# A change to a kernel

A Trainium2 kernel in raw Bass. Each change is traced through the code before it is run; then its result is given, and at the end why.

## The inputs

From the reference program:

~~~python
kernel_name = 'mk_early_fusion_d1_tok_img768_r4_aaea8b'
~~~

The reference program's inputs, by name, type and shape:

~~~text
x: float32 [8, 3, 96, 96]
txt: float32 [8, 128, 192]
L0_tok_proj_w: float32 [192, 768]
L0_tok_proj_b: float32 [192]
L0_tok_pos_embed: float32 [1, 36, 192]
L0_attn_e: float32 [2, 512, 192]
L0_attn_p: float32 [2, 512, 192]
L0_attn_ln_w: float32 [192]
L0_attn_W_qk: float32 [12, 192]
L0_attn_W_o: float32 [192, 2304]
L0_attn_wte: float32 [50257, 192]
L0_ffn_ln_w: float32 [192]
L0_ffn_w_router: float32 [192, 16]
L0_ffn_wi: float32 [16, 192, 768]
L0_ffn_wo: float32 [16, 768, 192]
~~~

## The kernel

This version passes the check below. Parts that the changes do not touch are left out, as marked.

~~~python
import numpy as np
import concourse.bass as bass
from concourse import mybir
from contextlib import ExitStack
NBATCH, SEQ, EMB, HEADS = 8, 164, 192, 12
IMG = 36
EF = 2 * IMG
SA = 128
SB = SEQ - SA
EC = 96
E0, E1 = 128, EMB - 128
HB = 3
NG = HEADS // HB
WCH = HEADS + HEADS // 2
NBT = 3
BP = NBATCH * SB // NBT
SLOTS = NBATCH + NBT
EXP, FF, CAP, T = 16, 768, 64, 112
FC = FF // 128
TOK = NBATCH * SEQ
MAXB = EXP + (TOK - EXP) // T
NSLOT = 4
VOCAB = 50257
WR = 14
WCHUNKS = VOCAB // 128 // WR
WTAIL = VOCAB - 128 * WR * WCHUNKS
WBUF = 4
WPLAIN = 6
XBUF = NSLOT
XROWS = (MAXB + 1) * T
ZB = 4
DIV = -(-(1 << 20) // T)
assert (TOK + T) * DIV < 1 << 24 and (TOK + T) * (DIV * T - (1 << 20)) < 1 << 20 and (MAXB + 1) % ZB == 0
D_X, D_BASE, D_RP, D_ROW, DW = 0, EMB, 2 * EMB, 2 * EMB + 1, 2 * EMB + 2
BIG = 1 << 20
C_ID, C_MA, C_MB, C_NA, C_NB, C_NBP = 0, 128, 256, 256 + SEQ, 257 + SEQ, 258 + SEQ
NCST = C_NBP + NBT
C_EM, C_ROW, C_BI = 0, EXP, EXP + SLOTS
C_MAT = C_BI + 1
PAIRS = [(i, b) for i in range(NBT) for b in range(NBATCH) if b * SB < (i + 1) * BP and (b + 1) * SB > i * BP]
M_TRI, M_BB, M_BX, M_BA = 0, 1, 4, 6
NMAT = M_BA + len(PAIRS)
NCST2 = C_MAT + NMAT * 128
NEG = -1e30
ORD = [0, 1, 2, 3, 4, 5, NBATCH, NBATCH + 1, 6, 7, NBATCH + 2]
KA = [ORD.index(b) for b in range(NBATCH)]
KB = [ORD.index(NBATCH + i) for i in range(NBT)]
GROUPS = [(0, 9), (9, 10), (10, 11)]
STAGE = [(0, 9), (9, SLOTS)]
def program(nc, patches, projw, projb, pos, txtA, txtB, txtBp, wqk, lnw, lnc, wte, wo_attn,
            flnw, wrt, wi, wo, cst_d, cst2_d, out):
    f32, f32r, bf16, i32 = mybir.dt.float32, mybir.dt.float32r, mybir.dt.bfloat16, mybir.dt.int32
    ALU, ACT = mybir.AluOpType, mybir.ActivationFunctionType
    X = mybir.AxisListType.X
    ds = bass.ds
    xd = nc.dram_tensor("dispatched", (XROWS + 3 * T, DW), f32).ap()
    ctx = ExitStack()
    with ctx:
        def sb(name, shape, dt=f32):
            return ctx.enter_context(nc.sbuf_tensor(name, shape, dt))
        def pb(name):
            return ctx.enter_context(nc.psum_tensor(name, [128, 512], f32))
        def sem(name):
            return ctx.enter_context(nc.semaphore(name))
# ... lines 65 to 70 left out
        H = sb("H", [128, SLOTS, EMB])
# ... lines 72 to 80 left out
        VW = E0 + 3 * E1
# ... lines 82 to 86 left out
        PA, PB = sb("PA", [128, HEADS, SA]), sb("PB", [HB * SB, NG, SEQ])
        PTA = [sb(f"PTA{x}", [128, HEADS, SA], f32r) for x in "HL"]
# ... lines 89 to 93 left out
        WIN, WON = 2 * FC * 128, FC * EMB
# ... lines 95 to 101 left out
        WSC = EMB // (NBATCH - 2)
# ... lines 103 to 150 left out
        cst_in, cst2_in, mat_in, pat_in, txt_in, hb_in, pos_in, w_in, late_in, wo_in = (sem(n) for n in
            ("cst_in", "cst2_in", "mat_in", "pat_in", "txt_in", "hb_in", "pos_in", "w_in", "late_in", "wo_in"))
        wte_in = [sem(f"wte_in{i}") for i in range(WBUF)]
        wte_first = [sem(f"wte_first{i}") for i in range(WBUF)]
        plain_in, plain_used = sem("plain_in"), sem("plain_used")
        wtail_in, wte_added, dve_step, pool_step = (sem(n) for n in ("wtail_in", "wte_added", "dve_step", "pool_step"))
# ... lines 157 to 185 left out
        def is0(b):
            return isinstance(b, int) and b == 0
        def slot_loads(s):
            return 16 * len(range(s + WBUF, WCHUNKS - WPLAIN, WBUF))
        def count_blocks(eng):
            eng.wait_ge(tab_ready, 1)
            return eng.value_load(nbI[0:1, 0:1], min_val=EXP, max_val=MAXB)
        def for_blocks(eng, nb, step):
            for q in range(XBUF):
                step(0, q)
            with eng.Fori(1, EXP // XBUF) as i:
                for q in range(XBUF):
                    step(i, q)
            with eng.If(EXP < nb):
                with eng.Fori(EXP // XBUF, (MAXB + XBUF - 1) // XBUF) as i:
                    for q in range(XBUF):
                        with eng.If(i * XBUF + q < nb):
                            step(i, q)
        def rows(eng, b, q):
            eng.dma_start(xb[q], xd[ds(b * T, T), :]).then_inc(x_in[q], 16)
        JBANK = (bO[0], bO[1], bO[0])
        def pt_round(q, x, bank):
            if q < 3:
                return PTA[x][:, 4 * q:4 * q + 4, :], bank[:, 0:4 * SA].rearrange("p (h s) -> p h s", h=4)
            if q == 3:
                return PTB0[x][:, :, :], bank[:, 0:HEADS * SB].rearrange("p (h s) -> p h s", h=HEADS)
            return PTB1[x][0:SB, :, :], bank[0:SB, 0:HEADS * SB].rearrange("p (h s) -> p h s", h=HEADS)
        def o_round(b, g):
            if g < 3:
                return oTA[:, 4 * g:4 * g + 4, :], bO[g % 2][:, 0:4 * SA].rearrange("p (h s) -> p h s", h=4)
            return oTB[:, 0:HEADS, ds(b * SB, SB)], bO[1][:, 0:HEADS * SB].rearrange("p (h s) -> p h s", h=HEADS)
        def e_round(b, g):
            if g < 3:
                return oTA[:, HEADS + 2 * g:HEADS + 2 * g + 2, :], bE[:, 0:2 * SA].rearrange("p (h s) -> p h s", h=2)
            return oTB[:, HEADS:WCH, ds(b * SB, SB)], bE[:, 0:6 * SB].rearrange("p (h s) -> p h s", h=6)
        wv = wte[0:128 * WR * WCHUNKS, :].rearrange("(p c r) e -> p c (r e)", p=128, c=WCHUNKS)
        block = ctx.enter_context(nc.Block())
        SPR = 5
        TPB = 6
        LAST = NBATCH - 1
        BANK = (1, 0, 0, 1, 0)
        def t_before(b, q):
            if q == "z":
                return TPB * b + 3
            return TPB * b + 1 + q + (q >= 2 and not (isinstance(b, int) and b == LAST))
        @block.sync
        def _(sp):
            def plain_loads(sp):
                sp.wait_ge(tok_ready, 5)
                for n in range(WPLAIN):
                    if n:
                        sp.wait_ge(plain_used, 4 * n)
                    sp.dma_start(plain, wv[:, WCHUNKS - WPLAIN + n, :]).then_inc(plain_in, 16)
            for part, arrived in ((slice(0, 3), pat_in), (slice(3, 6), pat2_in)):
                sp.dma_start(pw_sb[:, part, :], projw[:, part, :]).then_inc(arrived, 16)
                sp.dma_start(pat_sb[:, part, :], patches[:, part, :]).then_inc(arrived, 16)
            for p0, p1 in ((IMG, 116), (116, 128)):
                sp.dma_start(H[p0:p1, 0:NBATCH, :], txtA[p0 - IMG:p1 - IMG]).then_inc(txt_in, 16)
            sp.dma_start(H[0:BP, NBATCH:SLOTS, :], txtBp).then_inc(late_in, 16)
            sp.wait_ge(cst_in, 16)
            sp.wait_ge(hb_in, 16)
            sp.wait_ge(pos_in, 32)
            sp.wait_ge(w_in, 32)
            sp.wait_ge(txt_in, 32)
            for s in range(2):
                sp.dma_start(wchunk[s], wv[:, s, :]).then_inc(wte_first[s], 16)
            sp.dma_start(wo_sb[:, :, :], wo_attn).then_inc(wo_in, 16)
            for s in range(2, WBUF):
                sp.dma_start(wchunk[s], wv[:, s, :]).then_inc(wte_first[s], 16)
            sp.dma_start(cst2[:], cst2_d[:, 0:C_MAT]).then_inc(cst2_in, 16)
            sp.dma_start(wtail[:], wte[VOCAB - WTAIL:VOCAB, :]).then_inc(wtail_in, 16)
            plain_loads(sp)
            sp.dma_start(mat32, cst2_d[:, C_MAT:NCST2]).then_inc(mat_in, 16)
            for s in range(WBUF):
                sp.wait_ge(wte_in[s], slot_loads(s))
            sp.wait_ge(zero_ready, 1)
            for n in range(XROWS // (ZB * T)):
                sp.dma_start(xd[n * ZB * T:(n + 1) * ZB * T, :].rearrange("(p n) e -> p n e", n=ZB),
                             zeros[0:T, :].unsqueeze(1).to_broadcast([T, ZB, DW])).then_inc(zero_done, 16)
            def weights(e, q):
                sp.dma_start(wi_sb[q], wi[ds(e, 1)].rearrange("x p k c m -> (x p) k c m")).then_inc(wi_in[q], 16)
                sp.dma_start(wo_x[q], wo[ds(e, 1)].rearrange("x p c e -> (x p) c e")).then_inc(wox_in[q], 16)
            sp.wait_ge(acc_ready, 1)
            for q in range(NSLOT):
                weights(q, q)
            sp.wait_ge(scattered, 16 * SLOTS)
            for q in range(XBUF - 1):
                rows(sp, q, q)
            nb = count_blocks(sp)
            def block_loads(i, q, extra):
                b = i * XBUF + q
                if extra:
                    with sp.If(b + NSLOT < nb):
                        e = sp.value_load(beI[0:1, ds(b + NSLOT - EXP, 1)], min_val=0, max_val=EXP - 1)
                        sp.wait_ge(y_sum, b + 1)
                        weights(e, q)
                else:
                    sp.wait_ge(y_sum, b + 1)
                    weights(b + NSLOT, q)
            for q in range(XBUF):
                block_loads(0, q, False)
            with sp.Fori(1, EXP // XBUF - 1) as i:
                for q in range(XBUF):
                    block_loads(i, q, False)
            for q in range(XBUF - 1):
                block_loads(EXP // XBUF - 1, q, True)
            with sp.If(EXP < nb):
                block_loads(EXP // XBUF - 1, XBUF - 1, True)
                with sp.Fori(EXP // XBUF, (MAXB + XBUF - 1) // XBUF) as i:
                    for q in range(XBUF):
                        with sp.If(i * XBUF + q + 1 < nb):
                            block_loads(i, q, True)
            sp.wait_ge(y_out[0], (nb + 1) // 2 * 16)
            sp.sem_inc(even_stored, 1)
            sp.wait_ge(y_out[1], nb // 2 * 16)
            sp.sem_inc(odd_stored, 1)
            sp.wait_ge(drop_out, 16 * SLOTS)
        @block.gpsimd
        def _(pool):
            nc.gpsimd.memset(mhalf[:], -0.5).then_inc(pool_step, 1)
            nc.gpsimd.memset(oh[:, :, :], 0.0).then_inc(ohz_ready, 1)
            nc.gpsimd.memset(kp[:, :, :], 0.0).then_inc(ohz_ready, 1)
            for v in vB:
                nc.gpsimd.memset(v[:, :].bitcast(f32), 0.0).then_inc(vz_ready, 1)
            nc.gpsimd.memset(zB[:, :], 0.0).then_inc(vz_ready, 1)
            for t in PTB1:
                nc.gpsimd.memset(t[:, :, :].rearrange("p h s -> p (h s)").bitcast(f32), 0.0).then_inc(vz_ready, 1)
            for v in vA:
                for c in (E0, E0 + 2 * E1):
                    nc.gpsimd.memset(v[:, c:c + E1].bitcast(f32), 0.0).then_inc(vz_ready, 1)
            nc.gpsimd.memset(zeros[:], 0.0).then_inc(pool_step, 1)
            pool.wait_ge(pool_step, 2)
            nc.gpsimd.memset(zeros[:, D_ROW:D_ROW + 1], float(BIG)).then_inc(zero_ready, 1)
            def rsqrt(y, x, k):
                pool.wait_ge(var_ready, k)
                nc.gpsimd.tensor_tensor(y, x, mhalf[0:y.shape[0], 0:x.shape[1] * x.shape[2]].rearrange("p (a b) -> p a b", a=2),
                                        ALU.pow).then_inc(pow_ready, 1)
            for b in range(2):
                rsqrt(rstd[:, :, b:b + 1], nmr[:, :, b:b + 1], b + 1)
            def weigh(b, n, ks, gs=range(4)):
                pool.wait_ge(t_used, n)
                for g in gs:
                    hs, ss, dst = (slice(4 * g, 4 * g + 4), slice(0, SA), AwA) if g < 3 else (slice(0, HEADS), slice(SA, SEQ), AwB)
                    for k in ks:
                        o = dst[:, k, hs, :]
                        nc.gpsimd.tensor_tensor(o, zT[:, k, ss].unsqueeze(1).to_broadcast(list(o.shape)),
                                                w2[:, k, hs].unsqueeze(2).to_broadcast(list(o.shape)),
                                                ALU.mult).then_inc(aw_ready, 1)
            def add_wte(c):
                s, before = c % WBUF, c // WBUF
                if before == 1:
                    pool.wait_ge(wte_first[s], 16)
                else:
                    pool.wait_ge(wte_in[s], 16 * (before - 1))
                pool.dma_start(wchunk[s], wv[:, c, :], accum_op=ALU.add,
                               max_dma_last_dim=WR * EMB * 4 // 2).then_inc(wte_in[s], 16)
            def normalise(b, rounds=range(SPR)):
                for r in rounds:
                    pool.wait_ge(rn_ready, SPR * b + r + 1)
                    if r < 3:
                        t, q = PA[:, 4 * r:4 * r + 4, :], rn[:, 4 * r:4 * r + 4]
                    else:
                        q0 = 2 * (r - 3)
                        t, q = PB[:, q0:q0 + 2, :], rn[0:HB * SB, 12 + q0:14 + q0]
                    nc.gpsimd.tensor_tensor(t, t, q.unsqueeze(2).to_broadcast(list(t.shape)), ALU.mult).then_inc(p_ready, 1)
            pool.wait_ge(w2_ready, 1)
            weigh(0, 1, (1,))
            normalise(0, range(3))
            def iteration(b, c=None):
                normalise(b, range(3, SPR))
                n = t_before(b, "z") + 1
                weigh(b + 1, n, (0, 1), (0, 1))
                if c is not None:
                    add_wte(c)
                weigh(b + 1, n, (0, 1), (2,))
                normalise(b + 1, (0,))
                if is0(b):
                    rsqrt(rstd[:, :, 2:NBATCH], nmr[:, :, 2:NBATCH], 3)
                if c is not None:
                    add_wte(c + 1)
                normalise(b + 1, (1,))
                weigh(b + 1, n, (0, 1), (3,))
                if c is not None:
                    add_wte(c + 2)
                normalise(b + 1, (2,))
            def ffn_rsqrt(g):
                k0, k1 = GROUPS[g]
                rsqrt(rsq[:, :, k0:k1], var[:, :, k0:k1], 4 + g)
            for b in range(NBATCH - 2):
                iteration(b, WBUF + 3 * b)
            iteration(NBATCH - 2)
            normalise(LAST, range(3, SPR))
            ffn_rsqrt(0)
            def scatter(j):
                n = 128 if ORD[j] < NBATCH else BP
                nc.gpsimd.indirect_dma_start(out=xd[:, :], out_offset=bass.IndirectOffsetOnAxis(ap=posI[0:n, j:j + 1], axis=0),
                                             in_=pay[0:n, j, :], in_offset=None, bounds_check=XROWS - 1,
                                             oob_is_err=False).then_inc(scattered, 16)
            def to_out(rows, idx, s):
                nc.gpsimd.indirect_dma_start(out=out[:, :], out_offset=bass.IndirectOffsetOnAxis(ap=idx, axis=0),
                                             in_=rows, in_offset=None, bounds_check=TOK - 1, oob_is_err=False).then_inc(s, 16)
            pool.wait_ge(zero_done, 16 * (XROWS // (ZB * T)))
            n0 = STAGE[0][1]
            pool.wait_ge(pos_ready, 1)
            pool.wait_ge(rp_ready, 1)
            for j in range(n0):
                pool.wait_ge(cen_ready, j + 1)
                pool.wait_ge(base_ready, j + 1)
                scatter(j)
                if j == 0:
                    ffn_rsqrt(1)
                elif j == 4:
                    ffn_rsqrt(2)
            pool.wait_ge(pos_ready, 2)
            pool.wait_ge(rp_ready, 2)
            for j in range(n0, SLOTS):
                pool.wait_ge(cen_ready, j + 1)
                pool.wait_ge(base_ready, j + 1)
                scatter(j)
            nb = count_blocks(pool)
            def block_step(i, q):
                pool.wait_ge(y_ready, i * XBUF + q + 1)
                pool.sem_inc(pool_seq, 1)
                to_out(ysb[q % 2], yrow[q % 2][:, 0:1], y_out[q % 2])
            def drops(j):
                if j == 0:
                    pool.wait_ge(drop_ready, 1)
                n = 128 if ORD[j] < NBATCH else BP
                to_out(drow[0:n, ORD[j], :], dropI[0:n, j:j + 1], drop_out)
            for b in range(EXP):
                block_step(b // XBUF, b % XBUF)
                if 2 <= b < 2 + SLOTS:
                    drops(b - 2)
            with pool.If(EXP < nb):
                with pool.Fori(EXP // XBUF, (MAXB + XBUF - 1) // XBUF) as i:
                    for q in range(XBUF):
                        with pool.If(i * XBUF + q < nb):
                            block_step(i, q)
        @block.scalar
        def _(act):
            act.dma_start(cst[:], cst_d).then_inc(cst_in, 16)
            for dst, src in ((w2[:], wqk), (ln96[:], lnw)):
                act.dma_start(dst, src).then_inc(w_in, 16)
            for dst, src in ((posb, pos), (pbb, projb)):
                act.dma_start(dst, src).then_inc(pos_in, 16)
            act.dma_start(hB[:], txtB).then_inc(hb_in, 16)
            act.wait_ge(cst_in, 16)
            nc.scalar.activation(idb[:], ident, ACT.Copy).then_inc(bf_ready, 1)
            nc.scalar.activation(maskA[:], cst[:, C_MA:C_MA + SA], ACT.Copy).then_inc(bf_ready, 1)
            nc.scalar.activation(maskB[:], cst[:, C_MB:C_MB + SEQ], ACT.Copy).then_inc(bf_ready, 1)
            act.wait_ge(pat2_in, 32)
            for dst, src in ((lncol[:], lnc), (flnb[:], flnw), (wr_sb[:], wrt)):
                act.dma_start(dst, src).then_inc(late_in, 16)
            with nc.allow_non_contiguous_dma(reason="one column of 192 weights"):
                act.dma_start(flc[:], flnw[0:1, :].rearrange("o (k p) -> p (o k)", k=2)).then_inc(late_in, 16)
            def emb_copy(k):
                act.wait_ge(emb_ready, k + 1)
                nc.scalar.activation(embT[:, k, EF:NBATCH * IMG], bO[k][0:EC, EF:NBATCH * IMG], ACT.Copy).then_inc(embT_ready, 1)
            emb_copy(0)
            def zt_copy(n, par):
                act.wait_ge(t_ready, n)
                nc.scalar.activation(zT[:, :, :], bT[par][0:EC, 0:2 * SEQ].rearrange("p (k s) -> p k s", k=2),
                                     ACT.Copy).then_inc(t_used, 1)
            def values(b):
                act.wait_ge(z_ready, 2 * (b + 1))
                if not is0(b):
                    act.wait_ge(e_ready, 4 * b)
                for v, z, n in ((vA, zA, 128), (vB, zB, SB)):
                    nc.scalar.activation(v[0][0:n, 0:E0], z[0:n, 0:E0], ACT.Copy)
                    nc.scalar.activation(v[0][0:n, E0 + E1:E0 + 2 * E1], z[0:n, E0:EMB], ACT.Copy).then_inc(v_ready, 1)
            def exps(b, rounds):
                for r in rounds:
                    act.wait_ge(max_ready, SPR * b + r + 1)
                    bank = bS[r % 2]
                    if r < 3:
                        for j in range(4):
                            h = 4 * r + j
                            last = nc.scalar.activation(PA[:, h, :], bank[:, j * SA:(j + 1) * SA], ACT.Exp,
                                                        bias=negmax[:, h:h + 1], accum_out=lsum[:, h:h + 1])
                    else:
                        for j in range(2):
                            q = 2 * (r - 3) + j
                            last = nc.scalar.activation(PB[:, q, :], bank[0:HB * SB, j * SEQ:(j + 1) * SEQ], ACT.Exp,
                                                        bias=negmax[0:HB * SB, 12 + q:13 + q],
                                                        accum_out=lsum[0:HB * SB, 12 + q:13 + q])
                    last.then_inc(exp_ready, 1)
            def t_copy(b, q):
                act.wait_ge(t_ready, t_before(b, q) + 1)
                dst, src = pt_round(q, 0, bT[BANK[q]])
                nc.scalar.activation(dst, src, ACT.Copy).then_inc(t_used, 1)
            def o_copy(b, g):
                act.wait_ge(o_ready, 4 * b + g + 1)
                dst, src = o_round(b, g)
                nc.scalar.activation(dst, src, ACT.Copy, scale=lncol[:, 0:1]).then_inc(o_used, 1)
            def iteration(b, more=True):
                t_copy(b, 0)
                t_copy(b, 1)
                exps(b, range(3, SPR))
                if more:
                    zt_copy(t_before(b, "z") + 1, 1)
                o_copy(b, 0)
                t_copy(b, 2)
                o_copy(b, 1)
                o_copy(b, 2)
                if more:
                    exps(b + 1, (0,))
                t_copy(b, 3)
                t_copy(b, 4)
                if more:
                    exps(b + 1, (1,))
                o_copy(b, 3)
                if more:
                    values(b + 1)
                    exps(b + 1, (2,))
            zt_copy(1, 0)
            act.wait_ge(w2_ready, 1)
            act.wait_ge(t_used, 1)
            for h in range(HEADS):
                last = nc.scalar.activation(AwA[:, 0, h, :], zT[:, 0, 0:SA], ACT.Copy, scale=w2[:, 0, h:h + 1])
                if h % 4 == 3:
                    last.then_inc(aw0_ready, 1)
                if h == 3:
                    emb_copy(1)
            act.wait_ge(vz_ready, 9)
            values(0)
            exps(0, range(3))
            act.wait_ge(late_in, 16 * 5)
            iteration(0)
            with act.Fori(1, LAST - 1) as b:
                iteration(b)
            def bases(g, k0=None, k1=None):
                act.wait_ge(basepar_ready, g + 1)
                lo, hi = GROUPS[g]
                for k in range(lo if k0 is None else k0, hi if k1 is None else k1):
                    nc.scalar.activation(norm[:, k, :], H[:, ORD[k], :], ACT.Identity, bias=nmc[:, k:k + 1],
                                         scale=rsq[:, 1, k:k + 1]).then_inc(cen_ready, 1)
                    nc.scalar.activation(base[:, k, :], H[:, ORD[k], :], ACT.Identity, bias=nmb[:, k:k + 1],
                                         scale=rsq1[:, k:k + 1]).then_inc(base_ready, 1)
            def nt_copy(n):
                act.wait_ge(nT_sum, n + 1)
                j0, k = n // 2 * 4, n % 2
                nc.scalar.activation(nT[:, k, j0 * 128:(j0 + 4) * 128], bO[0][0:EC, 0:512], ACT.Copy).then_inc(nT_ready, 1)
            def nt_slot(done, j, bank):
                act.wait_ge(nT_sum, done)
                nc.scalar.activation(nT[:, :, j * 128:(j + 1) * 128], bank[0:EC, 0:256].rearrange("p (k n) -> p k n", k=2),
                                     ACT.Copy).then_inc(nT_ready, 1)
            def lx_exp():
                k0, k1 = STAGE[0]
                act.wait_ge(le_ready, 2)
                nc.scalar.activation(lx[:, k0:k1, :], lg[:, k0:k1, :], ACT.Exp).then_inc(lx_ready, 1)
            def slot_exp(k):
                act.wait_ge(le_ready, 3)
                act.wait_ge(basepar_ready, 1 + k - GROUPS[0][1] + 1)
                nc.scalar.activation(lx[:, k, :], lg[:, k, :], ACT.Exp, scale=rsq[:, 1, k:k + 1],
                                     accum_out=lsm[:, k:k + 1]).then_inc(lx_ready, 1)
# ... lines 541 to 583 left out
            def hidden(b):
                act.wait_ge(h0_sum, b + 1)
                nc.scalar.activation(hT[:, 0:4, :], bO[0][:, 0:4 * T].rearrange("p (c n) -> p c n", c=4), ACT.Relu).then_inc(h0_ready, 1)
            def block_step(i, q):
                b = i * XBUF + q
                hidden(b)
                if not (is0(i) and q == 0):
                    act.wait_ge(y_ready, b)
                rows(act, b + XBUF - 1, (q + XBUF - 1) % XBUF)
            LASTI = EXP // XBUF - 1
# ... lines 594 to 611 left out
        def _(dve):
            chain = [0]
            def link(ins):
                chain[0] += 1
                ins.then_inc(dve_step, 1)
                dve.wait_ge(dve_step, chain[0])
            def newton(x, y, t):
                link(nc.vector.tensor_tensor(t, y, y, ALU.mult))
                link(nc.vector.scalar_tensor_tensor(t, t, -0.5, x, ALU.mult, ALU.mult))
                link(nc.vector.scalar_tensor_tensor(y, t, 1.5, y, ALU.add, ALU.mult))
# ... lines 622 to 626 left out
            def add_patches(j):
                dve.wait_ge(tok_ready, j + 1)
                b, m = (j, 1) if j < 2 else (2 * (j - 1), 2)
                bank = (bT[0], bT[1], bE, bJ, bO[1])[j]
                nc.vector.tensor_tensor(H[0:IMG, b:b + m, :],
                                        bank[0:IMG, 0:m * EMB].rearrange("p (b e) -> p b e", b=m),
                                        posb.unsqueeze(1).to_broadcast([IMG, m, EMB]), ALU.add).then_inc(tok_added, 1)
                dve.wait_ge(tok_added, j + 1)
# ... lines 635 to 642 left out
            def row_sums(b0, b1):
                for b in range(b0, b1):
                    last = nc.vector.bn_stats(st6[:, 0, b, :], H[:, b, :])
                link(last)
            def variances(b0, b1):
                for b in range(b0, b1):
                    last = nc.vector.bn_aggr(mv[:, 0, b, :], st6[:, 0, b, :])
                link(last)
                nc.vector.tensor_scalar(nmr[:, :, b0:b1], mv[:, :, b0:b1, 1], 1.0 + eps, eps * eps, ALU.mult, ALU.add).then_inc(var_ready, 1)
            def factors(b0, b1, k):
                x, y, t = nmr[:, :, b0:b1], rstd[:, :, b0:b1], nwz[:, :, b0:b1]
                dve.wait_ge(pow_ready, k)
                newton(x, y, t)
                link(nc.vector.scalar_tensor_tensor(x, mv[:, :, b0:b1, 0], -1.0, y, ALU.mult, ALU.mult))
# ... lines 657 to 663 left out
            link(nc.vector.tensor_tensor(w2[:, :, :], w2[:, :, :], w2[:, :, :], ALU.mult))
            nc.vector.tensor_scalar(w2[:, :, :], w2[:, :, :], float(EMB) ** -0.5, None, ALU.mult).then_inc(w2_ready, 1)
            factors(0, 1, 1)
            def z(b):
                nc.vector.tensor_scalar(zA[:, :], H[:, ds(b, 1), :].rearrange("p b e -> p (b e)"), rstd[:, 0, ds(b, 1)],
                                        nmr[:, 0, ds(b, 1)], ALU.mult, ALU.add).then_inc(z_ready, 1)
                nc.vector.tensor_scalar(zB[0:SB, :], hB[:, ds(b, 1), :].rearrange("p b e -> p (b e)"), rstd[0:SB, 1, ds(b, 1)],
                                        nmr[0:SB, 1, ds(b, 1)], ALU.mult, ALU.add).then_inc(z_ready, 1)
            def row_max(b, r):
                dve.wait_ge(score_ready, SPR * b + r + 1)
                if r < 3:
                    nc.vector.tensor_reduce(negmax[:, 4 * r:4 * r + 4], bS[r % 2][:, :].rearrange("p (h s) -> p h s", h=4),
                                            X, ALU.max, negate=True).then_inc(max_ready, 1)
                else:
                    q = 12 + 2 * (r - 3)
                    nc.vector.tensor_reduce(negmax[0:HB * SB, q:q + 2], bS[r % 2][0:HB * SB, 0:2 * SEQ].rearrange("p (h s) -> p h s", h=2),
                                            X, ALU.max, negate=True).then_inc(max_ready, 1)
            def row_factor(b, r):
                dve.wait_ge(exp_ready, SPR * b + r + 1)
                n, q0, q1, c = (128, 4 * r, 4 * r + 4, C_NA) if r < 3 else (HB * SB, 6 + 2 * r, 8 + 2 * r, C_NB)
                nc.vector.reciprocal(rinv[0:n, q0:q1], lsum[0:n, q0:q1]).then_inc(rinv_ready, 1)
                dve.wait_ge(rinv_ready, SPR * b + r + 1)
                nc.vector.tensor_scalar(rn[0:n, q0:q1], rinv[0:n, q0:q1], cst[0:n, c:c + 1], None, ALU.mult).then_inc(rn_ready, 1)
            def t_low(b, q):
                dve.wait_ge(t_used, t_before(b, q) + 1)
                dst, src = pt_round(q, 1, bT[BANK[q]])
                nc.vector.tensor_tensor(dst, src, pt_round(q, 0, bT[0])[0], ALU.subtract).then_inc(tl_used, 1)
            def e_copy(b, g):
                dve.wait_ge(e_ready, 4 * b + g + 1)
                dst, src = e_round(b, g)
                nc.vector.tensor_scalar(dst, src, lncol[:, 1:2], None, ALU.mult).then_inc(e_used, 1)
            def value_low(b):
                dve.wait_ge(v_ready, 2 * (b + 1))
                for v, z, n in ((vA, zA, 128), (vB, zB, SB)):
                    nc.vector.tensor_tensor(v[1][0:n, 0:E0], z[0:n, 0:E0], v[0][0:n, 0:E0], ALU.subtract)
                    part = slice(E0 + E1, E0 + 2 * E1)
                    nc.vector.tensor_tensor(v[1][0:n, part], z[0:n, E0:EMB], v[0][0:n, part], ALU.subtract).then_inc(vl_ready, 1)
                dve.wait_ge(vl_ready, 2 * (b + 1))
            def plain_sum(b, k):
                dve.wait_ge(plain_in, 16 * (b + 1))
                q = slice(k * EMB // 4, (k + 1) * EMB // 4)
                nc.vector.tensor_reduce(psums.rearrange("p (n e) -> p n e", e=EMB)[:, ds(b, 1), q].rearrange("p n e -> p (n e)"),
                                        plain.rearrange("p (r e) -> p e r", e=EMB)[:, q, :], X, ALU.add).then_inc(plain_used, 1)
            def wo_sum(i):
                c = ds(i * WSC, WSC)
                nc.vector.tensor_reduce(ws[:, 0, c], wo_sb[:, 0:HEADS, c].rearrange("p h e -> p e h"), X, ALU.add)
                nc.vector.tensor_reduce(ws[:, 1, c], wo_sb[:, HEADS:WCH, c].rearrange("p h e -> p e h"), X, ALU.add).then_inc(ws_ready, 1)
            def chunk_rows(t, r0, r1):
                return t[:, r0 * EMB:r1 * EMB]
            def slot_add(s, t):
                for w in (s, t):
                    dve.wait_ge(wte_in[w], slot_loads(w))
                for r in (0, WR // 2):
                    a, b = (chunk_rows(wchunk[w], r, r + WR // 2) for w in (s, t))
                    last = nc.vector.tensor_tensor(a, a, b, ALU.add)
                link(last)
            def table_total():
                dve.wait_ge(plain_used, 4 * WPLAIN)
                dve.wait_ge(wtail_in, 16)
                w, p = wchunk[0], psums
                nc.vector.tensor_tensor(chunk_rows(p, 0, 3), chunk_rows(p, 0, 3), chunk_rows(p, 3, 6), ALU.add)
                link(nc.vector.tensor_tensor(chunk_rows(w, 0, 7), chunk_rows(w, 0, 7), chunk_rows(w, 7, 14), ALU.add))
                link(nc.vector.tensor_tensor(chunk_rows(w, 0, 3), chunk_rows(w, 0, 3), chunk_rows(p, 0, 3), ALU.add))
                link(nc.vector.tensor_tensor(chunk_rows(w, 0, 3), chunk_rows(w, 0, 3), chunk_rows(w, 3, 6), ALU.add))
                nc.vector.tensor_tensor(chunk_rows(w, 0, 1), chunk_rows(w, 0, 1), chunk_rows(w, 1, 2), ALU.add)
                link(nc.vector.tensor_tensor(chunk_rows(w, 2, 3), chunk_rows(w, 2, 3), chunk_rows(w, 6, 7), ALU.add))
                link(nc.vector.tensor_tensor(wsum[:, :], chunk_rows(w, 0, 1), chunk_rows(w, 2, 3), ALU.add))
                nc.vector.tensor_tensor(wsum[0:WTAIL, :], wsum[0:WTAIL, :], wtail[:, :], ALU.add).then_inc(acc_ready, 1)
            def residual_b(i):
                dve.wait_ge(jb_ready, i + 1)
                j = NBATCH + i
                nc.vector.tensor_tensor(H[0:BP, j, :], JBANK[i][0:BP, 0:EMB], H[0:BP, j, :], ALU.add).then_inc(jb_used, 1)
                dve.wait_ge(jb_used, i + 1)
            def residual(b):
                dve.wait_ge(j_ready, b + 1)
                row = H[:, ds(b, 1), :].rearrange("p b e -> p (b e)")
                nc.vector.tensor_tensor(row, bJ[:, 0:EMB], row, ALU.add).then_inc(j_used, 1)
# ... lines 741 to 758 left out
            def b_rows(b):
                row_max(b, 3)
                row_max(b, 4)
                row_factor(b, 3)
                row_factor(b, 4)
            def iteration(b):
                t_low(b, 0)
                t_low(b, 1)
                b_rows(b)
                e_copy(b, 0)
                t_low(b, 2)
                e_copy(b, 1)
                e_copy(b, 2)
                if is0(b):
                    variances(2, NBATCH)
                if not is0(b):
                    plain_sum(b, 0)
                row_max(b + 1, 0)
                if is0(b):
                    plain_sum(b, 0)
                plain_sum(b, 1)
                t_low(b, 3)
                row_factor(b + 1, 0)
                t_low(b, 4)
                row_max(b + 1, 1)
                plain_sum(b, 2)
                e_copy(b, 3)
                row_factor(b + 1, 1)
                value_low(b + 1)
                dve.wait_ge(t_ready, t_before(b, "z") + 1)
                if is0(b):
                    factors(2, NBATCH, 3)
                z(b + 2)
                row_max(b + 1, 2)
                plain_sum(b, 3)
                row_factor(b + 1, 2)
                if not is0(b):
                    wo_sum(b - 1)
                residual(b)
            iteration(0)
            dve.wait_ge(late_in, 16 * 5)
            link(nc.vector.tensor_tensor(wr_sb[:, :, :], wr_sb[:, :, :], flc[:, :].unsqueeze(2).to_broadcast([EC, 2, EXP]), ALU.mult))
            nc.vector.memset(oneX[:], 1.0).then_inc(wr_ready, 1)
            dve.wait_ge(wo_in, 16)
            with dve.Fori(1, NBATCH - 2) as b:
                iteration(b)
            def centred_router():
                dve.wait_ge(avg_sum, 1)
                link(nc.vector.scalar_tensor_tensor(wr_sb[:, :, :], bO[0][0:EC, 2:2 + EXP].unsqueeze(1).to_broadcast([EC, 2, EXP]),
                                                    -1.0 / EMB, wr_sb[:, :, :], ALU.mult, ALU.add))
            def mean():
                nc.vector.tensor_scalar(avg[:, :], bO[0][:, 0:2], 1.0 / VOCAB, None, ALU.mult).then_inc(avg_ready, 1)
            def mean_rows():
                dve.wait_ge(c_ready, 1)
                nc.vector.tensor_scalar(cN[:, :], bO[0][:, 0:EMB], cst[:, C_NA:C_NA + 1], -1.0, ALU.mult, ALU.mult)
                nc.vector.tensor_copy(cS[:, :], bO[0][:, 0:EMB]).then_inc(c_used, 1)
                dve.wait_ge(c_used, 1)
                for q in range(2):
                    rows4 = H[:, 4 * q:4 * q + 4, :]
                    nc.vector.tensor_tensor(rows4, rows4, cN[:, :].unsqueeze(1).to_broadcast([128, 4, EMB]), ALU.add).then_inc(hc_ready, 1)
            def mean_text():
                for i in range(NBT):
                    last = nc.vector.scalar_tensor_tensor(H[:, NBATCH + i, :], cS[:, :], cst[:, C_NBP + i:C_NBP + i + 1],
                                                          H[:, NBATCH + i, :], ALU.mult, ALU.add)
                last.then_inc(hc_ready, 1)
                dve.wait_ge(hc_ready, 3)
            def row_stats(k0, k1):
                for k in range(k0, k1):
                    last = nc.vector.bn_stats(fst[:, k, :], H[:, ORD[k], :])
                link(last)
            def variance(g):
                k0, k1 = GROUPS[g]
                for k in range(k0, k1):
                    last = nc.vector.bn_aggr(fmv[:, k, :], fst[:, k, :])
                link(last)
                v = fmv[:, k0:k1, 1]
                link(nc.vector.tensor_scalar(var[:, 0, k0:k1], v, 1e-5, None, ALU.add))
                nc.vector.tensor_scalar(var[:, 1, k0:k1], v, 1.0 + 1e-6, 1e-11, ALU.mult, ALU.add).then_inc(var_ready, 1)
            def row_scales(g):
                k0, k1 = GROUPS[g]
                dve.wait_ge(pow_ready, 4 + g)
                newton(var[:, :, k0:k1], rsq[:, :, k0:k1], nwt[:, :, k0:k1])
            def base_factors(g):
                k0, k1 = GROUPS[g]
                nc.vector.scalar_tensor_tensor(nmc[:, k0:k1], fmv[:, k0:k1, 0], -1.0, rsq[:, 1, k0:k1], ALU.mult, ALU.mult)
                link(nc.vector.tensor_scalar(rsq1[:, k0:k1], rsq[:, 0, k0:k1], 1.0, None, ALU.add))
                nc.vector.scalar_tensor_tensor(nmb[:, k0:k1], fmv[:, k0:k1, 0], -1.0, rsq[:, 0, k0:k1], ALU.mult,
                                               ALU.mult).then_inc(basepar_ready, 1)
            def part(t, B):
                return t[:, STAGE[B][0]:STAGE[B][1]]
# ... lines 849 to 863 left out
            def exponents():
                (k0, k1), s = STAGE[0], STAGE[0][1] - STAGE[0][0]
                nc.vector.tensor_tensor(part(lg, 0), part(lg, 0), rsq[:, 1, k0:k1].unsqueeze(2).to_broadcast([128, s, EXP]),
                                        ALU.mult).then_inc(le_ready, 1)
            def probability(B):
                if B:
                    dve.wait_ge(lx_ready, 3)
                else:
                    dve.wait_ge(lx_ready, 1)
                    link(nc.vector.tensor_reduce(part(lsm, B), part(lx, B), X, ALU.add))
                nc.vector.reciprocal(pay[:, STAGE[B][0]:STAGE[B][1], D_RP], part(lsm, B)).then_inc(rp_ready, 1)
            def homes(B):
                link(nc.vector.tensor_scalar(part(drop, B), part(lidx, B), float(T), float(BIG + EXP * T), ALU.mult, ALU.add))
            def keep(B):
                (k0, k1), s = STAGE[B], STAGE[B][1] - STAGE[B][0]
                dve.wait_ge(oh_ready, B + 1)
                dve.wait_ge(rank_ready, B + 1)
                nc.vector.scalar_tensor_tensor(part(kp, B), bS[1][:, (SLOTS + k0) * EXP:(SLOTS + k1) * EXP].rearrange("p (j x) -> p j x", j=s),
                                               float(CAP), part(oh, B), ALU.is_lt, ALU.mult).then_inc(kp_ready, 1)
                dve.wait_ge(kp_ready, B + 1)
            def place(B):
# ... lines 885 to 889 left out
                link(nc.vector.tensor_scalar(capI[:, B, :], cnt, float(T - 1), float(DIV), ALU.add, ALU.mult))
                link(nc.vector.tensor_scalar(capI[:, B, :], capI[:, B, :], 20, None, ALU.logical_shift_right))
                link(nc.vector.tensor_scalar(capF[:, B, :], capI[:, B, :], float(T), float(T), ALU.mult, ALU.max))
                if B:
                    link(nc.vector.tensor_tensor(capB[:, :], capF[:, 1, :], capF[:, 0, :], ALU.subtract))
                else:
                    link(nc.vector.tensor_scalar(capB[:, :], capF[:, 0, :], -float(T), None, ALU.add))
                link(nc.vector.tensor_tensor_scan(cum[:, B, :], oneX[:, :], capB[:, :], cum[:, 0, EXP - 1:EXP] if B else 0.0,
                                                  ALU.mult, ALU.add))
# ... lines 899 to 915 left out
                nc.vector.tensor_tensor(part(posI, B), part(drop, B), part(posF, B), ALU.add).then_inc(pos_ready, 1)
                if not B:
                    link(nc.vector.scalar_tensor_tensor(shift[:, :], cst2[:, C_EM:C_EM + EXP], -float(T), first[:, 0, :],
                                                        ALU.mult, ALU.subtract))
# ... lines 920 to 1000 left out
            link(nc.vector.tensor_copy(beI[:, 0:MAXB], bS[0][0:1, 0:MAXB]))
            link(nc.vector.tensor_scalar(beI[:, 0:MAXB], beI[:, 0:MAXB], EXP - 1, None, ALU.bitwise_and))
            nc.vector.tensor_scalar(nbI[:, 0:1], cum[0:1, 1, EXP - 1:EXP], 1.0 / T, EXP + 0.25, ALU.mult, ALU.add).then_inc(tab_ready, 1)
            dve.wait_ge(base_ready, SLOTS)
# ... lines 1005 to 1015 left out
            def xt_copy(b):
                dve.wait_ge(xT_sum, b + 1)
                nc.vector.tensor_tensor(xT, bT[1][0:EC, 0:2 * T].rearrange("p (k n) -> p k n", k=2),
                                        flc[:, :].unsqueeze(2).to_broadcast([EC, 2, T]), ALU.mult).then_inc(xT_ready, 1)
            nb = count_blocks(dve)
            xt_copy(0)
            def block_step(i, q):
                b, p = i * XBUF + q, q % 2
                dve.wait_ge(h1_sum, b + 1)
                nc.vector.tensor_scalar(hT[:, 4:6, :], bO[1][:, 0:2 * T].rearrange("p (c n) -> p c n", c=2), 0.0, None,
                                        ALU.max).then_inc(h1_ready, 1)
                xt_copy(b + 1)
                if q >= 2 or not is0(i):
                    dve.wait_ge(y_out[p], (i * 2 + q // 2) * 16)
                nc.vector.tensor_copy(yrow[p][:, :], xb[q][:, D_ROW:D_ROW + 1])
                dve.wait_ge(y_sum, b + 1)
                nc.vector.scalar_tensor_tensor(ysb[p], bE[0:T, 0:EMB], xb[q][:, D_RP:D_RP + 1], xb[q][:, D_BASE:D_BASE + EMB],
                                               ALU.mult, ALU.add).then_inc(y_ready, 1)
            for_blocks(dve, nb, block_step)
        @block.tensor
        def _(pe):
            SPLIT = ((0, 0), (1, 0), (0, 1))
            def mm(o, l, r, start=True, stop=True):
                return nc.tensor.matmul(o, l, r, start=start, stop=stop, skip_group_check=True)
            def stay_warm(bank, n):
                for _ in range(n):
                    mm(bank[:, :], ones[:, :], ones[:, :].unsqueeze(1).to_broadcast([128, 4, 128]))
# ... lines 1043 to 1045 left out
            def embed(o, k2, n0, n1):
                for k in range(6):
                    last = mm(o, pw_sb[:, k, k2 * EC:(k2 + 1) * EC], pat_sb[:, k, n0:n1], k == 0, k == 5)
                return last
            def embed_rows(b, k0, k1):
                for k in range(k0, k1):
                    last = mm(bT[b][0:IMG, 0:EMB], pat_sb[:, k, b * IMG:(b + 1) * IMG], pw_sb[:, k, :], k == 0, k == 5)
                if k1 == 6:
                    last.then_inc(tok_ready, 1)
            def token_transpose(j):
                bank = (bE, bJ, bO[1])[j - 1]
                for c in range(4):
                    b, k = 2 * j + c // 2, c % 2
                    last = nc.tensor.transpose(bank[0:IMG, c * EC:(c + 1) * EC], embT[:, k, b * IMG:(b + 1) * IMG], ident[0:EC, 0:EC])
                last.then_inc(tok_ready, 1)
# ... lines 1061 to 1066 left out
            HS = HB * SB
            mask4 = maskA[:, :].unsqueeze(1).to_broadcast([128, 4, SA])
            mask2 = maskB[0:HS, :].unsqueeze(1).to_broadcast([HS, 2, SEQ])
            def z_transpose(b, par):
                pe.wait_ge(z_ready, 2 * (b + 1))
                pe.wait_ge(cst_in, 16)
                for k in range(2):
                    nc.tensor.transpose(bT[par][0:EC, k * SEQ:k * SEQ + SA], zA[:, k * EC:(k + 1) * EC], ident)
                    last = nc.tensor.transpose(bT[par][0:EC, k * SEQ + SA:k * SEQ + SA + 128], zB[:, k * EC:(k + 1) * EC], ident)
                last.then_inc(t_ready, 1)
            def score(b, r, first=False):
# ... lines 1078 to 1083 left out
                else:
                    pe.wait_ge(aw_ready, 8 * b - 4 + min(2 * r + 2, 8))
                if not first:
                    pe.wait_ge(exp_ready, SPR * b + max(r - 1, 0))
                if r < 3:
# ... lines 1089 to 1119 left out
            def value(b, g):
# ... lines 1121 to 1138 left out
                last.then_inc(o_ready, 1)
                if g or not is0(b):
                    pe.wait_ge(e_used, 4 * b + g)
                for odd in range(2):
# ... lines 1143 to 1153 left out
            def project(b, c0, c1):
                last_batch = isinstance(b, int) and b == LAST
                if c0 == 0:
                    pe.wait_ge(wo_in, 16)
                    if not is0(b):
                        pe.wait_ge(j_used, b)
                    if not last_batch:
                        pe.wait_ge(o_used, 4 * b + 3)
                        pe.wait_ge(e_used, 4 * b + 3)
# ... lines 1163 to 1170 left out
            def b_scores(b):
                score(b, 3)
                score(b, 4)
            def start(b):
                p_transpose(b, 0)
                if is0(b):
                    score(b, 3)
                    p_transpose(b, 1)
                    score(b, 4)
                else:
                    p_transpose(b, 1)
                    b_scores(b)
# ... lines 1183 to 1191 left out
            def wte_mean():
                pe.wait_ge(acc_ready, 1)
                pe.wait_ge(jb_used, 1)
                pe.wait_ge(wr_ready, 1)
                mm(bO[0][:, 0:1], wsum[:, 0:E0], one[:, :])
                mm(bO[0][0:E1, 1:2], wsum[:, E0:EMB], one[:, :])
                mm(bO[0][E1:128, 1:2], wsum[:, E0:EMB], one[:, :])
                for k in range(2):
                    last = mm(bO[0][0:EC, 2:2 + EXP], one[0:EC, 0:1].to_broadcast([EC, EC]), wr_sb[:, k, :], k == 0, k == 1)
                last.then_inc(avg_sum, 1)
            def mean_projected():
                pe.wait_ge(avg_ready, 1)
                pe.wait_ge(ws_ready, NBATCH - 2)
                for k in range(2):
                    last = mm(bO[0][:, 0:EMB], avg[:, k:k + 1].to_broadcast([128, 128]), ws[:, k, :], k == 0, k == 1)
                last.then_inc(c_ready, 1)
            def project_b(i, c0=0, c1=WCH):
                if c0 == 0:
                    done = 4 * NBATCH if i == 2 else 4 * (LAST - 1) + 3
                    pe.wait_ge(o_used, done)
                    pe.wait_ge(e_used, done)
                for c in range(c0, c1):
                    last = mm(JBANK[i][0:BP, 0:EMB], oTB[:, c, i * BP:(i + 1) * BP], wo_sb[:, c, :], c == 0, c == WCH - 1)
                if c1 == WCH:
                    last.then_inc(jb_ready, 1)
            def h_transpose(n):
                pe.wait_ge(hc_ready, 1 if n < 2 else 3)
                if n:
                    pe.wait_ge(nT_ready, n)
                else:
                    pe.wait_ge(c_used, 1)
                j0, k = n // 2 * 4, n % 2
                for j in range(4):
                    last = nc.tensor.transpose(bO[0][0:EC, j * 128:(j + 1) * 128], H[:, ORD[j0 + j], k * EC:(k + 1) * EC], ident)
                last.then_inc(nT_sum, 1)
            def slot_transpose(j, bank):
                for k in range(2):
                    last = nc.tensor.transpose(bank[0:EC, k * 128:(k + 1) * 128], H[:, ORD[j], k * EC:(k + 1) * EC], ident)
                last.then_inc(nT_sum, 1)
            def iteration(b, final=False):
                start(b)
                pe.wait_ge(tl_used, 5 * b + 1)
                if is0(b):
                    pe.wait_ge(tok_added, 5)
                z_transpose(b + 1, 1)
                value(b, 0)
                p_transpose(b, 2)
                value(b, 1)
                value(b, 2)
                if final:
                    project_b(0)
                    project_b(1)
                pe.wait_ge(t_used, t_before(b, "z") + 1)
                score(b + 1, 0)
                p_transpose(b, 3)
                if final:
                    wte_mean()
                project(b, 0, 4)
                if final:
                    mean_projected()
                p_transpose(b, 4)
                score(b + 1, 1)
                if final:
                    h_transpose(0)
                    pe.wait_ge(jb_used, 2)
                value(b, 3)
                if final:
                    h_transpose(1)
                project(b, 4, 10)
                if final:
                    h_transpose(2)
                score(b + 1, 2)
                if final:
                    h_transpose(3)
                project(b, 10, WCH)
            iteration(0)
            with pe.Fori(1, LAST - 1) as b:
                iteration(b)
            iteration(LAST - 1, True)
            def logits(j0, j1, done):
                pe.wait_ge(nT_ready, done)
                for j in range(j0, j1):
                    for k in range(2):
                        last = mm(bS[1][:, j * EXP:(j + 1) * EXP], nT[:, k, j * 128:(j + 1) * 128], wr_sb[:, k, :], k == 0, k == 1)
                if j1 in (STAGE[0][1], SLOTS):
                    last.then_inc(lg_ready, 1)
            tri = mat[:, M_TRI, :]
            def rank_cols(k0, k1):
                return bS[1][:, (SLOTS + k0) * EXP:(SLOTS + k1) * EXP]
            def text_rank(i):
                k = KB[i]
                o = rank_cols(k, k + 1)
                mm(o, mat[:, M_BB + i, :], oh[:, k, :], True, False)
                if i:
                    mm(o, mat[:, M_BX + i - 1, :], oh[:, KB[i - 1], :], False, False)
                own = [m for m, (ii, b) in enumerate(PAIRS) if ii == i]
                for m in own:
                    last = mm(o, mat[:, M_BA + m, :], oh[:, KA[PAIRS[m][1]], :], False, m == own[-1])
                return last
            def expert_rank(B):
                pe.wait_ge(kp_ready, B + 1)
                gk, end = bT[0], (SLOTS + 1) * EXP
                lo, hi = STAGE[B]
                mm(gk[:, lo * EXP:hi * EXP], tri, kp[:, lo:hi, :].rearrange("p j x -> p (j x)"), not B, False)
                for j in range(lo, hi):
                    last = mm(gk[:, (j + 1) * EXP:end].rearrange("p (j x) -> p j x", x=EXP), ones[:, :],
                              kp[:, j, :].unsqueeze(1).to_broadcast([128, SLOTS - j, EXP]), False, j == SLOTS - 1)
                last.then_inc(grank_ready, 1)
# ... lines 1300 to 1346 left out
            def x_transpose(q, at):
                pe.wait_ge(x_in[q], at)
                for k in range(2):
                    last = nc.tensor.transpose(bT[1][0:EC, k * T:(k + 1) * T], xb[q][:, k * EC:(k + 1) * EC], ident[0:T, 0:T])
                last.then_inc(xT_sum, 1)
            x_transpose(0, 16)
            def block_step(i, q):
# ... lines 1354 to 1365 left out
                pe.wait_ge(h0_ready, b + 1)
                if not (is0(i) and q == 0):
                    pe.wait_ge(y_ready, b)
                for c in range(FC):
# ... lines 1370 to 1374 left out
def constants():
    p = np.arange(128)
    c = np.zeros((128, NCST), np.float32)
    c[:, C_ID:C_ID + 128] = np.eye(128)
    c[:, C_MA:C_MA + SA] = np.where(p[None, :] > p[:, None], NEG, 0)
    c[:, C_MB:C_MB + SEQ] = np.where(np.arange(SEQ)[None, :] > SA + p[:, None] % SB, NEG, 0)
    c[:, C_NA] = 1.0 / (p + 1)
    c[:, C_NB] = 1.0 / (SA + p % SB + 1)
# ... lines 1383 to 1392 left out
    m = np.zeros((128, NMAT, 128), np.float32)
    m[:, M_TRI] = p[:, None] < p[None, :]
    def batch(i):
        return np.where(p < BP, (i * BP + p) // SB, -1 - i)
    for i in range(NBT):
        same = batch(i)[:, None] == batch(i)[None, :]
        m[:, M_BB + i] = same & (p[:, None] < p[None, :]) & (p[:, None] < BP)
        if i:
            m[:, M_BX + i - 1] = batch(i - 1)[:, None] == batch(i)[None, :]
    for n, (i, b) in enumerate(PAIRS):
        m[:, M_BA + n] = (batch(i) == b)[None, :]
    return c, np.concatenate([d, m.reshape(128, NMAT * 128)], 1)
def kernel(**inputs):
# ... lines 1406 to 1409 left out
    P, G = 16, 6
# ... lines 1411 to 1434 left out
    args = [nc.dram_tensor("in_" + k, v.shape, mybir.dt.from_np(v.dtype), kind="ExternalInput").ap() for k, v in arrays.items()]
    out = nc.dram_tensor("out", (TOK, EMB), mybir.dt.float32, kind="ExternalOutput").ap()
# ... lines 1437 to 1440 left out
~~~

## The check

Each version is built for the chip and then run in the instruction-level simulator with its race detector on. The run must end, and the outputs must be finite and agree with the reference within bounds. A version can fail by a data race, a semaphore race, a deadlock, NaN or inf, wrong values, a read of memory that it has not written, or a refusal by the build. The simulator fills memory that was never written with NaN and refuses most reads of bytes that still belong to an earlier tile.

## Change 1, to the kernel above

~~~diff
--- before.py
+++ after.py
@@ -351,28 +351,28 @@
             pool.wait_ge(w2_ready, 1)
             weigh(0, 1, (1,))
             normalise(0, range(3))
-            def iteration(b, c=None):
+            def iteration(b, chunks=()):
                 normalise(b, range(3, SPR))
                 n = t_before(b, "z") + 1
                 weigh(b + 1, n, (0, 1), (0, 1))
-                if c is not None:
+                for c in chunks[0:1]:
                     add_wte(c)
                 weigh(b + 1, n, (0, 1), (2,))
                 normalise(b + 1, (0,))
                 if is0(b):
                     rsqrt(rstd[:, :, 2:NBATCH], nmr[:, :, 2:NBATCH], 3)
-                if c is not None:
-                    add_wte(c + 1)
+                for c in chunks[1:2]:
+                    add_wte(c)
                 normalise(b + 1, (1,))
                 weigh(b + 1, n, (0, 1), (3,))
-                if c is not None:
-                    add_wte(c + 2)
+                for c in chunks[2:3]:
+                    add_wte(c)
                 normalise(b + 1, (2,))
             def ffn_rsqrt(g):
                 k0, k1 = GROUPS[g]
                 rsqrt(rsq[:, :, k0:k1], var[:, :, k0:k1], 4 + g)
             for b in range(NBATCH - 2):
-                iteration(b, WBUF + 3 * b)
+                iteration(b, range(WBUF + 2 + 16 * b // 6, WBUF + 2 + 16 * (b + 1) // 6))
             iteration(NBATCH - 2)
             normalise(LAST, range(3, SPR))
             ffn_rsqrt(0)
~~~

### Trace

1. The diff, hunk by hunk.
 - `def iteration(b, chunks=())` on the Pool queue takes a sequence in place of a first chunk number `c=None`.
 - Three guards `if c is not None` become loops over `chunks[0:1]`, `chunks[1:2]`, `chunks[2:3]`. Each calls `add_wte(c)`, which touches `wchunk[c % 4]`, `wte_first` and `wte_in`.
 - The call becomes `iteration(b, range(WBUF + 2 + 16 * b // 6, WBUF + 2 + 16 * (b + 1) // 6))` for b = 0..5.
 - `iteration(NBATCH - 2)` keeps the default, now an empty tuple.
 - No buffer, PSUM bank, shape or semaphore is added.

2. Python form. Slicing a `range` gives a `range`, and slicing `()` gives `()`, so all three loops build. The loop variable `c` is local and nothing later in `iteration` reads it. `iteration(6)` issues no accumulate, as before. No operand differs in kind: the DMA still comes from Pool with `accum_op=ALU.add`, which the Trainium skill's DMA page ties to the GpSimd queue. The form is sound.

3. The chunk constants. `VOCAB // 128` is 392 and 392 // 14 = 28, so `WCHUNKS` = 28. `WPLAIN` = 6, so `plain_loads` covers chunks 22..27. SP's direct loads into `wchunk[s]` cover chunks 0..3 (`range(2)`, then `range(2, WBUF)`). Chunks 4..21, eighteen of them, remain for accumulation. The old call gave 4 + 3b, +1, +2 for b = 0..5, which is exactly 4..21.

4. The new ranges by hand. `16 * b // 6` is evaluated as (16b) // 6: 0, 2, 5, 8, 10, 13, 16 for b = 0..6. With the offset 6 the trips are:
 - b=0: chunks 6, 7
 - b=1: chunks 8, 9, 10
 - b=2: chunks 11, 12, 13
 - b=3: chunks 14, 15
 - b=4: chunks 16, 17, 18
 - b=5: chunks 19, 20, 21

 No trip exceeds three, so the three slices lose nothing. That makes sixteen chunks, 6..21. Chunks 4 and 5 are in no range.

5. Could chunks 4 and 5 be fetched elsewhere? SP issues `wv[:, s, :]` for s = 0..3 and `wv[:, WCHUNKS - WPLAIN + n, :]` for n = 0..5, which is 22..27. The Pool block is printed whole, and `add_wte` is called only inside `iteration`. The left-out lines are the same in the passing version. There, `slot_loads` already counts exactly the eighteen accumulates as the full amount, so nothing printed supplies the two missing ones.

6. First trips through `add_wte`. Chunk 6: s = 2, `before` = 6 // 4 = 1, so `pool.wait_ge(wte_first[s], 16)`. SP increments `wte_first[2]` by 16 once its load lands. The accumulate follows and raises `wte_in[2]` to 16. Chunk 7: s = 3, `before` = 1, and `wte_in[3]` reaches 16 in the same way. Does an accumulate here overlap its slot's initial load? The wait for the full 16 on `wte_first` orders them; the skill's DMA page says that only the full count means the data has landed. This trip is clean.

7. Iteration 0 has no third chunk. Does some wait depend on that position? The neighbours `weigh(b + 1, n, (0, 1), (3,))` and `normalise(b + 1, (2,))` carry their own waits on `t_used` and `rn_ready`, and they increment `aw_ready` and `p_ready` as before. The missing call took with it only its own wait and its `wte_in` increment. Nothing else in that trip changes.

8. Iteration 1, first chunk: c = 8, s = 0, `before` = 2. The branch is `pool.wait_ge(wte_in[s], 16 * (before - 1))`, that is `wte_in[0]` >= 16. Who raises `wte_in[0]`? Only an `add_wte` with c % 4 == 0. In the old order chunk 4 did so before chunk 8. In the new list the first such chunk is 8 itself, whose DMA sits behind this very wait. SP's load of slot 0 raises `wte_first[0]`, a different semaphore. `wte_in[0]` stays at 0 and Pool never gets past this wait.

9. The same holds for slot 1: chunk 9 waits for `wte_in[1]` >= 16, which chunk 5 would have supplied. Slots 2 and 3 would be sound: chunk 10 waits for `wte_in[2]` >= 16, given by chunk 6, and chunk 11 for `wte_in[3]` >= 16, given by chunk 7.

10. What the stuck wait holds back. In `iteration(1)` Pool has issued `normalise(1, range(3, SPR))` and `weigh(2, ..., (0, 1))`; `weigh(2, ..., (2,))`, `normalise(2, ...)` and all later Pool work sit behind it. PE's `score(b, r)` waits `aw_ready` at 8b - 4 + min(2r + 2, 8), so b = 2, r = 2 needs 18. By hand, `weigh(0, 1, (1,))` gives 4 increments, iteration 0 gives 8 and iteration 1's first call gives 4, for 16. PE's `score(2, 2)` therefore also stalls, and with it the scores and outputs. Part of `score` is left out, but this printed wait stands.

11. Even apart from Pool's stall, the end counts cannot be met. `slot_loads(0)` = 16 * len(range(4, 22, 4)) = 16 * 5 = 80, and the new list has only chunks 8, 12, 16, 20 in slot 0, for at most 64. SP's `sp.wait_ge(wte_in[s], slot_loads(s))` and DVE's `slot_add` both ask for the full count. `slot_loads(1)` is also 80, against 64 from 9, 13, 17, 21. Slots 2 and 3 need 64 and would have 64. SP stalls before the zeroing of `xd`.

12. Does some other failure come first? The accumulates issued before the stall, chunks 6 and 7, are on separate slots, each ordered by its first load. No new increment shares a wait, and no fresh bytes are read. The missing rows would have given wrong sums, but the totals are never reached.

13. Weighing. The certain fault, on every schedule, is `wte_in[0]` >= 16 for chunk 8, which no increment can ever satisfy; the shortfall at `slot_loads` is a second blocked wait of the same kind. The wrong table mean would come later and is never reached. The forecast is a hang, with Pool stuck in iteration 1, PE behind it on `aw_ready` and SP on `wte_in[0]`.

Verdict before the run: it deadlocks (chance of passing: 2 in 100).

### Result

The version deadlocked.

~~~text
DeadlockException: Deadlock detected!
simulate(): machine quiescent with 14 timeline(s) still parked — deadlock:
  Core 0: PL waits for an instruction of its own.
  The program has branches, so an instruction said to be still to come may never run.
  Core 0: PL is stuck at I-496 (DMACopy, kernel.py:340): wte_in0 (Sem110) is 0 and must be >= 16. PL I-496 (DMACopy, kernel.py:340) would add 16, but PL is stuck at it; 3 more instructions would add to it.
  Core 0: DVE is stuck at I-1776 (TensorReduce, kernel.py:675): score_ready (Sem137) is 12 and must be >= 13. PE I-2671 (Matmult, kernel.py:1039) adds 1 on each pass of its loop, and PE is stuck in that loop at I-2828; 11 more instructions would add to it.
  Core 0: ACT is stuck at I-1102 (Activation, kernel.py:463): max_ready (Sem138) is 12 and must be >= 13. DVE I-1639 (TensorReduce, kernel.py:679) adds 1 on each pass of its loop, and DVE is stuck in that loop at I-1776; 11 more instructions would add to it.
  C
~~~

## Trying a fix

Step 8 found it: PL's I-496, chunk 8's accumulate, needs `wte_in0` >= 16 and reads 0; the 3 more instructions are chunks 12, 16, 20. Chunks 4 and 5 must be issued first. Doing that before iteration 0 preserves the new ranges and also mends slot 1 and both totals.

~~~diff
--- before.py
+++ after.py
@@ -352,4 +352,6 @@
             weigh(0, 1, (1,))
             normalise(0, range(3))
+            for c in range(WBUF, WBUF + 2):
+                add_wte(c)
             def iteration(b, chunks=()):
                 normalise(b, range(3, SPR))
~~~

Chunks 4 and 5 wait only for `wte_first[0]` and `wte_first[1]`, whose SP loads depend on input loads alone. Chunks 8 and 9 then find their 16, and slots 0 and 1 reach 80. Each slot keeps its order of accumulates, every one behind the previous full count. The new risk is Pool waiting earlier, before `normalise(0, range(3, SPR))`, but nothing it waits for needs Pool. A pass is very likely. Chance of passing: 95 in 100.

The patched version passed the check.

The pass confirms the two added calls together with the new ranges: chunks 4 to 21 are all issued, Pool gets past chunk 8 and both totals are met. It does not test the slots apart, and the patched version was not run on a chip. The patch cures the fault and keeps every range of the change. No other printed place needs mending.

## Why change 1 failed

A counted wait can be met only by increments of instructions that come before it on its own queue, or that stand on another queue and are not themselves held back by it. In `add_wte` the wait for the previous accumulate in a slot is counted from the chunk's number, so every slot's sequence has to begin with its `before` = 1 chunk. The old call began at `WBUF`, which gave each slot that first chunk. The rule comes from the code and the message. A chip would hang as well (not run): the Trainium skill's page on debugging hangs lists unsatisfiable semaphore waits as a cause.

The trace in hindsight. The trace's forecast was right. Step 8 decided it, and step 10's 16 against 18 agrees with the `score_ready` line. Step 11's shortfall in slots 0 and 1 is the same omission; the patched version does not have it.

Step 13 is false in "SP on `wte_in[0]`". By the printed code DVE stops at `row_max(2, 2)` before `plain_sum(1, 3)`, so `plain_used` is 7 and SP waits for 8 inside `plain_loads`; the part of the message shown does not name SP.

Step 7 is false in "Nothing else in that trip changes": its first two calls become chunks 6 and 7 instead of 4 and 5.

Step 10 leans on the partly unseen `score`, which the result bears out.

To carry over. When a change renumbers chunks that share slots through counted waits, list every chunk by slot and check that the chunks whose increments each wait counts are still issued and are not held back by that wait, and that the final count per slot is met.
